# A change to a kernel

A Trainium2 kernel in raw Bass. Each change is traced through the code before it is run; then its result is given, and at the end why.

## The inputs

The reference program's inputs, by name, type and shape:

~~~text
x: float32 [4, 256, 128]
ctx_768: float32 [4, 512, 96]
g_xattn: float32 [2]
g_ffn: float32 [2]
L0_xattn_Wq: float32 [128, 128]
L0_xattn_bq: float32 [128]
L0_xattn_Wk: float32 [96, 128]
L0_xattn_bk: float32 [128]
L0_xattn_Wv: float32 [96, 128]
L0_xattn_bv: float32 [128]
L0_ffn_w_gate: float32 [352, 128]
L0_ffn_w_up: float32 [352, 128]
L0_ffn_w_down: float32 [128, 352]
L1_xattn_Wq: float32 [128, 128]
L1_xattn_bq: float32 [128]
L1_xattn_Wk: float32 [96, 128]
L1_xattn_bk: float32 [128]
L1_xattn_Wv: float32 [96, 128]
L1_xattn_bv: float32 [128]
L1_xattn_W1: float32 [128, 256]
L1_xattn_b1: float32 [256]
L1_xattn_W2: float32 [256, 128]
L1_xattn_b2: float32 [128]
L1_ffn_Wr: float32 [128, 8]
L1_ffn_W1: float32 [8, 128, 512]
L1_ffn_b1: float32 [8, 512]
L1_ffn_W2: float32 [8, 512, 128]
L1_ffn_b2: float32 [8, 128]
~~~

## The kernel

This version passes the check below. Parts that the changes do not touch are left out, as marked.

~~~python
from contextlib import ExitStack
import concourse.bass as bass
from concourse import mybir
ALU = mybir.AluOpType
ACT = mybir.ActivationFunctionType
AX_X = mybir.AxisListType.X
F32 = mybir.dt.float32
BF16 = mybir.dt.bfloat16
I32 = mybir.dt.int32
U32 = mybir.dt.uint32
P = 128
B, LQ, D = 4, 256, 128
LK, DT = 512, 96
NT = LQ // P
NC = LK // P
H, DH = 16, 8
HG, NG = 4, 4
FI = 352
QB = 16
E, F = 8, 512
# ... lines 21 to 26 left out
H_RING = 2
FC = F // P
# ... lines 29 to 32 left out
STACK = len(Q_PARTS) * DH
FILL = 112
ROWS = FILL + 3
FIRST = FILL - STACK
PAY = 2 * D + 4
TOKEN, GATE, X3 = D, D + 1, D + 4
BLANKS = 13
BLANK_AT = [(0, "hqT0"), (0, "cT"), (0, "q1"), (1, "s0"), (1, "gate0"), (1, "hqT0"), (1, "cT"), (1, "q1"), (2, "aT"),
# ... lines 41 to 47 stand in the diff
        (16, 46, 119, 277, "k1"), (19, 69, 131, 247, "s1"), (14, 61, 398, 634, "w_out"),
        (20, 67, 123, 415, "k1_rest"), (18, 80, 140, 283, "v1"), (21, 81, 137, 268, "pT1"),
        (24, 68, 124, 433, "k1_mid"), (22, 82, 141, 278, "pv1"), (25, 31, 47, 117, "w_turn"),
        (23, 106, 226, 489, "k1_last"), (15, 64, 169, 536, "k1_store"),],
    "B": [
        (34, 84, 154, 285, "b_stat"), (37, 90, 149, 288, "b_ln"), (40, 99, 200, 294, "xq_amax"),
        (42, 102, 205, 305, "xq_inv"), (43, 103, 213, 314, "xq_exp"), (44, 104, 215, 318, "xq_magic"),
        (45, 105, 216, 320, "xq_add"), (49, 107, 219, 330, "xq_sub"), (50, 100, 228, 351, "xqT"),
# ... lines 56 to 112 left out
        self.sem, self.names, self.made = sem, names, 0
        self.at = {n: i + 1 for i, n in enumerate(names)}
        assert len(self.at) == len(names)
    def step(self, b, name):
        self.made += 1
        assert self.made == b * len(self.names) + self.at[name], (b, name, self.made)
        return self.sem, 1
    def after(self, b, name):
        return self.sem, b * len(self.names) + self.at[name]
def ln_names(p):
    return [f"{p}_stat0", f"{p}_stat1", f"{p}_mv0", f"{p}_mv1"]
def root_names(p):
# ... lines 125 to 134 stand in the diff
K_PARTS_MADE, Q_PARTS_MADE = ["k1r", "k1c"], ["q1r", "q1c"]
B_PE = ["xqT", "gate0", "up0", "gate1", "up1", "hqT0", "down0", "hqT1", "down1", "cT", "q1"]
B_ACT = ["xqT", "th0", "th1", "hqT0", "hqT1", "c_ln0", "c_ln1", "cT", "q1", "q1a"]
B_DVE = [f"{n}{t}" for t in range(NT) for n in ("u", "h")] + ["x20", "x21"] + ln_names("c")
# ... lines 139 to 152 left out
def flamingo_kernel(nc, a):
    out = a["out"]
    with ExitStack() as ctx:
        def sb(name, shape, dt=F32):
            return ctx.enter_context(nc.sbuf_tensor(name, shape, dt))
        def pb(name, shape, dt=F32):
            return ctx.enter_context(nc.psum_tensor(name, shape, dt))
        def sem(name):
            return ctx.enter_context(nc.semaphore(name))
# ... lines 162 to 164 left out
        ident = sb("ident", [P, P])
# ... lines 166 to 177 left out
        wq0 = sb("wq0", [P, P])
        wk0 = sb("wk0", [DT + 1, P])
# ... lines 180 to 183 left out
        bq = sb("bq", [P, 1])
        bqs = sb("bqs", [P, 2])
# ... lines 186 to 191 left out
        guT = sb("guT", [P, 2 * FI])
        downT = sb("downT", [P, 3 * D])
# ... lines 194 to 199 left out
        b1_tiles = sb("b1_tiles", [P, TILES * FC])
        w2e = sb("w2e", [P, E * F])
# ... lines 202 to 208 stand in the diff
        v0 = sb("v0", [P, NC * D])
        v_all = sb("v_all", [P, B * NC * D])
        v_live = sb("v_live", [P, NC * H * 32])
# ... lines 212 to 217 left out
        ln_a = sb("ln_a", [P, LQ])
        ln_b = sb("ln_b", [P, LQ])
# ... lines 220 to 226 stand in the diff
        rt0 = sb("rt0", [P, NT])
        p0 = sb("p0", [P, LK])
        p0T = sb("p0T", [P, LK])
        x1_all = sb("x1_all", [P, B * LQ])
        NH = NT * FI
# ... lines 232 to 239 left out
        xqT = sb("xqT", [P, LQ])
        th = sb("th", [P, FI])
        u = sb("u", [P, FI])
        hid = sb("hid", [P, NT * FI])
        hq = hid
        hqT = sb("hqT", [P, 3 * P])
        x2 = x_in
# ... lines 247 to 249 left out
        qs = sb("qs", [ROWS, NG * HG * LQ], BF16)
        ks = sb("ks", [ROWS, NG * HG * LK], BF16)
# ... lines 252 to 256 left out
        pT = sb("pT", [P, 2 * HG * NC * LQ])
        qw_in, w_norm, w_exp, w_add = (pT[:, i * NQW:(i + 1) * NQW] for i in range(4))
        at = [4 * NQW]
        def room(n, dt=F32):
            w = n if dt == F32 else n // 2
            at[0] += w
            r = pT[:, at[0] - w:at[0]]
            return r if dt == F32 else r.bitcast(dt)
        w_amax, w_scale, w_bump, w_inv = (room(NQW // QB) for _ in range(4))
# ... lines 266 to 271 stand in the diff
        o1 = sb("o1", [P, LQ])
        oT = sb("oT", [P, LQ])
        hT = sb("hT", [P, 2 * LQ])
        x2b = sb("x2b", [P, LQ])
        pay = sb("pay", [P, NT * PAY])
# ... lines 277 to 306 left out
        xg = pT[:, 0:TILES * PAY]
        eo = pT[:, TILES * PAY:o]
        xgT = pT[:, o:o + XT_RING * P]
        ehT = pT[:, o + XT_RING * P:o + XT_RING * P + H_RING * F]
# ... lines 311 to 325 stand in the diff
        rdve, rpool, ract = Steps(sem("r_dve"), R_DVE), Steps(sem("r_pool"), R_POOL), Steps(sem("r_act"), ["b_ln0", "b_ln1"])
        hdve, hpool = Steps(sem("h_dve"), H_DVE), Steps(sem("h_pool"), H_POOL)
        k1_parts, k1_mid = Steps(sem("k1_parts_made"), K_PARTS_MADE), Steps(sem("k1_mid_made"), ["k1b"])
        q1_parts, q1_mid = Steps(sem("q1_parts_made"), Q_PARTS_MADE), Steps(sem("q1_mid_made"), ["q1b"])
        scores, maxima = Steps(sem("scores_ready"), SCORES), Steps(sem("maxima_ready"), SCORES)
        splits, turned = Steps(sem("maxima_split"), SPLITS), Steps(sem("maxima_turned"), GROUPS)
        copied = Steps(sem("maxima_copied"), GROUPS)
        scoresT, probs = Steps(sem("scoresT_ready"), UNITS), Steps(sem("probs_ready"), UNITS)
        values, ou_ready = Steps(sem("values_ready"), GROUPS), Steps(sem("ou_ready"), GROUPS)
        x2b_ready, live = Steps(sem("x2b_ready"), ["x2b"]), Steps(sem("v_live_ready"), ["live"])
        tpe, tact = Steps(sem("tail_pe"), T_PE), Steps(sem("tail_act"), T_ACT)
        dact = Steps(sem("d_act"), D_ACT)
        tdve, tpool = Steps(sem("tail_dve"), T_DVE), Steps(sem("tail_pool"), T_POOL)
        ctx_loaded, x_loaded, x_rest_loaded = sem("ctx_loaded"), sem("x_loaded"), sem("x_rest_loaded")
        wk_loaded, wv_loaded, wq_loaded, w1_loaded, w_loaded = (sem("wk_loaded"), sem("wv_loaded"), sem("wq_loaded"),
                                                                sem("w1_loaded"), sem("w_loaded"))
        qw_loaded, ew_loaded, b12_loaded = sem("qw_loaded"), sem("ew_loaded"), sem("b12_loaded")
        g_loaded, b2_loaded = sem("g_loaded"), sem("b2_loaded")
        ones_done, consts = sem("ones_done"), sem("consts")
# ... lines 345 to 350 stand in the diff
        set_dve, set_act, set_pe = sem("set_dve"), sem("set_act"), sem("set_pe")
        w_dve, tg_ready, perm_ready, bq1_ready, bqs_ready = (sem("w_dve"), sem("tg_ready"),
                                                                       sem("perm_ready"), sem("bq1_ready"),
                                                                       sem("bqs_ready"))
# ... lines 355 to 406 left out
        def _(sp):
# ... lines 408 to 452 left out
            def ctxT(b):
                if 0 < b < B - 1:
                    sp.wait_ge(*ape.after(b, "ctxT"))
                    load_ctx(sp, b + 1)
            def k1_store(b):
                sp.wait_ge(*k1_parts.after(b, "k1c"))
                p = r3(k1p[:, :], 3)
                store_parts(sp, b, k_parts, (p, p[:, 0:2, :], p[:, 0:1, :]), LK, kp_stored)
            def q1_store(b):
                sp.wait_ge(*q1_parts.after(b, "q1c"))
                p = r3(q1p[:, :], 3)
# ... lines 464 to 476 stand in the diff
                def f(b):
                    sp.wait_ge(*copied.after(b, f"g{g}"))
                    sp.dma_start(stacked(qs, g, LQ, FILL, ROWS),
                                 nmT[:, g * LQ:(g + 1) * LQ]).then_inc(nm_loaded[g], 16)
                return f
            def b2_in(b):
                if b == B - 1:
                    sp.wait_ge(*live.after(b, "live"))
# ... lines 485 to 493 left out
        def mm(o, l, r, start=True, stop=True, **k):
            return nc.tensor.matmul(o, l, r, start=start, stop=stop, **k)
        def mm4(o, l, r, start=True, stop=True):
            for j in range(4):
                last = nc.tensor.matmul(o[32 * j:32 * j + 32, :], l[:, 32 * j:32 * j + 32], r, start=start, stop=stop,
                                        skip_group_check=True)
            return last
        def transposes(o, i, n, w=P):
            for c in range(n):
                last = nc.tensor.transpose(o[:, c * P:(c + 1) * P], i[:, c * w:(c + 1) * w], ident[:, :])
            return last
        def keep_busy(n):
            for _ in range(n):
                mm(psG[:, :], onesb[:, :], k1p[:, 0:LK])
        BUSY = {"oT0": 1, "oT1": 2, "outT": 2, "w1": 1, "w2": 3, "dT": 10, "logit": 1, "rank": 4}
        def pe_steps(pe):
            s = {}
            def step(name):
                return lambda f: s.__setitem__(name, f)
            @step("ctxT")
# ... lines 514 to 531 stand in the diff
                    pe.wait_ge(perm_ready, 2)
                pe.wait_ge(*kv_act.after(b, "v0"))
                mm4(psX[:, :], wk1[:, :], ctxT[:, :]).then_inc(*kv_pe.step(b, "k1"))
            for name, w in (("v0", wv0), ("v1", wv1)):
                @step(name)
# ... lines 537 to 577 stand in the diff
                    return
                pe.wait_ge(w_dve, 10)
                transposes(psA, w_add, 4).then_inc(set_pe, 1)
                transposes(psA[:, 512:1024], w_add[:, 512:1024], 2).then_inc(set_pe, 1)
                for c in range(3):
                    w = min(P, FI - c * P)
                    last = nc.tensor.transpose(psB[0:w, c * P:(c + 1) * P], w_add[:, 6 * D + c * P:6 * D + c * P + w],
                                               ident[:, :])
                last.then_inc(set_pe, 1)
            @step("xqT")
            def _(b):
                if b:
                    pe.wait_ge(*bact.after(b - 1, "q1a"))
                pe.wait_ge(*rpool.after(b, "xq_out"))
                transposes(psG, xq, NT).then_inc(*bpe.step(b, "xqT"))
            for t in range(NT):
                @step(f"gate{t}")
# ... lines 595 to 613 stand in the diff
                def _(b, t=t):
# ... lines 615 to 624 stand in the diff
            def _(b):
                pe.wait_ge(*bact.after(b, "cT"))
                mm4(psG[:, 0:LQ], wq1[:, :], ln_cT[:, :]).then_inc(*bpe.step(b, "q1"))
            for g in range(NG):
                for i in range(8):
# ... lines 630 to 643 left out
                    def _(b, g=g, i=i):
# ... lines 645 to 654 left out
                        for c in range(2):
                            o = (n % 2) * 512 + c * LQ
                            cc = 2 * (i % 2) + c
                            last = mm(psA[:, o:o + LQ], stacked(ks, g, LK)[:, j * LK + cc * P:j * LK + (cc + 1) * P],
# ... lines 659 to 661 left out
                def _(b, g=g):
# ... lines 663 to 670 left out
                    for t in range(NT):
                        c0 = (g * NT + t) * 3 * HG
                        last = nc.tensor.transpose(bankb[0:3 * HG, t * P:(t + 1) * P], nmp[:, c0:c0 + 3 * HG],
# ... lines 674 to 676 left out
                def _(b, g=g):
# ... lines 678 to 686 left out
                    for c in range(NC):
                        for j in range(HG):
                            v = v_live[:, (c * H + HG * g + j) * 32:(c * H + HG * g + j + 1) * 32]
                            o = (((g % 2) * HG + j) * NC + c) * LQ
                            last = mm(psC[32 * j:32 * j + 32, 0:LQ], v, pT[:, o:o + LQ], c == 0, c == NC - 1,
# ... lines 692 to 709 left out
            def _(b):
                pe.wait_ge(*tdve.after(b, "o1"))
                transposes(psX, o1, NT).then_inc(*tpe.step(b, "outT"))
# ... lines 713 to 835 left out
        def act_ln(act, b, p, n, src, dst, steps, pool):
            act.wait_ge(*pool.after(b, f"{p}_shift"))
            for t in range(NT):
                o = n * NT + t
                nc.scalar.activation(dst(t), src(t), ACT.Identity, bias=shift[:, o:o + 1],
                                     scale=rstd[:, o:o + 1]).then_inc(*steps.step(b, f"{p}_ln{t}"))
        def act_steps(act):
            s = {}
            def step(name):
                return lambda f: s.__setitem__(name, f)
# ... lines 846 to 848 left out
            def _(b):
                act_ln(act, b, "a", 0, tile(x_in, b * LQ), tile(ln_a), aact, apool)
            @step("b_ln")
            def _(b):
                if b:
                    act.wait_ge(*rpool.after(b - 1, "xq_norm"))
                act_ln(act, b, "b", 1, tile(x1_all, b * LQ), tile(ln_b), ract, rpool)
            @step("c_ln")
            def _(b):
                act_ln(act, b, "c", 2, tile(x2, b * LQ), tile(ln_c), bact, bpool)
            @step("d_ln")
# ... lines 860 to 877 stand in the diff
                act.wait_ge(*kv_pe.after(b, "k1"))
                if b:
                    act.wait_ge(*k1_parts.after(b - 1, "k1r"))
                    act.wait_ge(kp_stored, 48 * b)
                nc.scalar.copy(k1T[:, :], psX[:, :]).then_inc(*kv_act.step(b, "k1"))
                nc.scalar.copy(k1p[:, 0:LK], psX[:, :]).then_inc(*kv_act.step(b, "k1a"))
            @step("k1_mid")
            def _(b):
                act.wait_ge(*k1_parts.after(b, "k1r"))
                nc.scalar.copy(k1p[:, LK:2 * LK], k1r[:, :]).then_inc(*k1_mid.step(b, "k1b"))
            @step("q1_mid")
            def _(b):
                act.wait_ge(*q1_parts.after(b, "q1r"))
                nc.scalar.copy(q1p[:, LQ:2 * LQ], q1r[:, :]).then_inc(*q1_mid.step(b, "q1b"))
            @step("v1")
            def _(b):
                act.wait_ge(*kv_pe.after(b, "v1"))
                nc.scalar.copy(v_all[:, b * NC * D:(b + 1) * NC * D],
                               psX[:, :]).then_inc(*kv_act.step(b, "v1"))
            @step("aT")
            def _(b):
                act.wait_ge(*ape.after(b, "aT"))
                nc.scalar.copy(lnT[:, :], psD[:, 0:LQ]).then_inc(*aact.step(b, "aT"))
            @step("q0")
            def _(b):
# ... lines 903 to 931 stand in the diff
                    return
                act.wait_ge(set_pe, 1)
                nc.scalar.copy(guT[:, 0:512], psA[:, 0:512]).then_inc(set_act, 1)
                act.wait_ge(set_pe, 2)
                nc.scalar.copy(guT[:, 512:2 * FI], psA[:, 512:2 * FI]).then_inc(set_act, 1)
                act.wait_ge(set_pe, 3)
                nc.scalar.copy(downT[:, 0:2 * D], psB[:, 0:2 * D])
                nc.scalar.copy(downT[0:FI - 2 * P, 2 * D:3 * D], psB[0:FI - 2 * P, 2 * D:3 * D]).then_inc(set_act, 1)
            @step("xqT")
            def _(b):
                act.wait_ge(*bpe.after(b, "xqT"))
                nc.scalar.copy(xqT[:, :], psG[:, 0:LQ]).then_inc(*bact.step(b, "xqT"))
            @step("cT")
            def _(b):
                act.wait_ge(*bpe.after(b, "cT"))
                nc.scalar.copy(ln_cT[:, :], psG[:, 0:LQ]).then_inc(*bact.step(b, "cT"))
            @step("q1")
            def _(b):
# ... lines 950 to 955 left out
                for dst, name in ((q1T[:, :], "q1"), (q1p[:, 2 * LQ:3 * LQ], "q1a")):
                    nc.scalar.activation(dst, psG[:, 0:LQ], ACT.Identity, bias=bqs[:, 1:2],
                                         scale=float(DH) ** -0.5).then_inc(*bact.step(b, name))
# ... lines 959 to 977 left out
            def _(b):
                act.wait_ge(*tpe.after(b, "outT"))
                nc.scalar.copy(oT[:, :], psX[:, 0:LQ]).then_inc(*tact.step(b, "outT"))
            @step("w1")
            def _(b):
                act.wait_ge(*tpe.after(b, "w1"))
                for c in range(2):
                    nc.scalar.activation(hT[:, c * LQ:(c + 1) * LQ], psX[:, c * LQ:(c + 1) * LQ], ACT.Relu,
                                         bias=ff_b1[:, c:c + 1]).then_inc(*tact.step(b, f"h{c}"))
            @step("dT")
            def _(b):
                act.wait_ge(*tpe.after(b, "dT"))
                nc.scalar.copy(dT[:, :], psX[:, 0:LQ]).then_inc(*tact.step(b, "dT"))
            @step("route")
            def _(b):
                act.wait_ge(*tpool.after(b, "d_rs"))
                act.wait_ge(*tdve.after(b, "lsub"))
                for t in range(NT):
                    nc.scalar.activation(lexp[:, t * E:(t + 1) * E], lsub[:, t * E:(t + 1) * E], ACT.Exp,
                                         scale=rstd[:, 3 * NT + t:3 * NT + t + 1]).then_inc(*tact.step(b, f"lexp{t}"))
# ... lines 998 to 1056 left out
        def quant_shares(dve, s, names, steps, pool, p, src, n, o, before=None):
            ob, nb = o // QB, n // QB
            amax, scale, bump, inv = (x[:, ob:ob + nb] for x in (q_amax, q_scale, q_bump, q_inv))
            norm, exp, add = (x[:, o:o + n] for x in (q_norm, q_exp, q_add))
# ... lines 1061 to 1088 left out
        def dve_steps(dve):
            s = {}
            def step(name):
                return lambda f: s.__setitem__(name, f)
            def x(b, t):
                return x_in[:, b * LQ + t * P:b * LQ + (t + 1) * P]
            def x1(b, t):
                return x1_all[:, b * LQ + t * P:b * LQ + (t + 1) * P]
            @step("a_stat")
            def _(b):
                if b < 2:
                    dve.wait_ge(x_loaded if b == 0 else x_rest_loaded, 16)
                dve_stat(dve, b, adve, "a", lambda t: x(b, t), 0)
# ... lines 1102 to 1138 stand in the diff
                    dve.wait_ge(*tpe.after(b, f"oT{t}"))
                    o = psX[:, :].rearrange("p (h e) -> p h e", e=32)
                    nc.vector.reciprocal(orc[:, t * H:(t + 1) * H].rearrange("p (h o) -> p h o", o=1),
                                         o[:, :, DH:DH + 1]).then_inc(*tdve.step(b, f"orc{t}"))
                    dve.wait_ge(*tdve.after(b, f"orc{t}"))
                    nc.vector.tensor_tensor(r3(o1[:, t * D:(t + 1) * D], H), o[:, :, 0:DH],
# ... lines 1145 to 1151 stand in the diff
                if b:
                    dve.wait_ge(*hpool.after(b - 1, "hq1_out"))
            parts = ("amax", "inv", "exp", "magic", "add", "sub")
            quant_shares(dve, s, [f"xq_{x}" for x in parts], rdve, rpool, "xq", ln_b[:, :], LQ, 0, rows_ready)
            for t in range(NT):
                quant_shares(dve, s, [f"hq_{x}{t}" for x in parts], hdve, hpool, f"hq{t}", hid[:, t * FI:(t + 1) * FI], FI,
                             t * FI, lambda b, t=t: dve.wait_ge(*bdve.after(b, f"h{t}")))
            @step("c_stat")
            def _(b):
                dve.wait_ge(*bdve.after(b, "x21"))
                dve_stat(dve, b, bdve, "c", lambda t: x2[:, b * LQ + t * P:b * LQ + (t + 1) * P], 2)
# ... lines 1163 to 1191 left out
            def _(b):
                if b:
                    return
                w_step(nc.vector.tensor_tensor(w_add, w_norm, w_exp, ALU.add))
            @step("w_sub")
            def _(b):
                if b:
                    return
                w_step(nc.vector.tensor_tensor(w_add, w_add, w_exp, ALU.subtract))
# ... lines 1201 to 1229 left out
            pv = r3(pay[:, :], NT)
# ... lines 1231 to 1235 left out
            def _(b):
                dve.wait_ge(*tpe.after(b, "w2"))
# ... lines 1238 to 1243 stand in the diff
            def _(b):
                dve_stat(dve, b, tdve, "d", lambda t: pay[:, t * PAY + X3:t * PAY + X3 + D], 3)
            @step("logit")
            def _(b):
                dve.wait_ge(*tpe.after(b, "logit"))
                nc.vector.tensor_reduce(lmx[:, :], lg, AX_X, ALU.max).then_inc(*tdve.step(b, "lmx"))
            @step("equal")
            def _(b):
                dve.wait_ge(*tdve.after(b, "lmx"))
                nc.vector.tensor_tensor(r3(leq[:, :], NT), lg, wide(lmx[:, :], E),
                                        ALU.is_ge).then_inc(*tdve.step(b, "leq"))
# ... lines 1255 to 1262 left out
            def _(b):
                dve.wait_ge(*tdve.after(b, "lrank"))
                nc.vector.tensor_reduce(lfirst[:, :], r3(lrank[:, :], NT), AX_X,
                                        ALU.max).then_inc(*tdve.step(b, "lfirst"))
# ... lines 1267 to 1274 left out
            def _(b):
                dve.wait_ge(*tact.after(b, "lexp1"))
                nc.vector.tensor_reduce(lsum[:, :], r3(lexp[:, :], NT), AX_X, ALU.add).then_inc(*tdve.step(b, "lsum"))
# ... lines 1278 to 1298 left out
        def dve_tile(dve, k):
# ... lines 1300 to 1302 left out
            gate = slot(xg, k, PAY)[:, GATE:GATE + 1]
            nc.vector.scalar_tensor_tensor(slot(eo, k, D), b2_all[:, bass.ds(e * D, D)], gate,
                                           slot(xg, k, PAY)[:, X3:X3 + D], ALU.mult, ALU.add).then_inc(e_base, 1)
            dve.wait_ge(e_base, k + 1)
            dve.wait_ge(e_down, k + 1)
            nc.vector.scalar_tensor_tensor(slot(eo, k, D), down_bank(k), gate, slot(eo, k, D), ALU.mult, ALU.add
# ... lines 1309 to 1327 stand in the diff
                if b == 0:
                    dve.wait_ge(bq1_ready, 1)
                    nc.vector.tensor_scalar(bqs[:, 1:2], psB[:, 512:513], float(DH) ** -0.5, None,
                                            ALU.mult).then_inc(bqs_ready, 1)
                    nc.vector.tensor_copy(b1T[:, :], psB[:, 520:520 + FC * E]).then_inc(bias_dve2, 1)
                    dve.wait_ge(w_loaded, 16 * 6)
                    nc.vector.scalar_tensor_tensor(wrc[:, :], psB[:, 560:560 + E], -1.0 / D, wr[:, :], ALU.mult,
                                                   ALU.add).then_inc(wr_centred, 1)
# ... lines 1336 to 1421 left out
        def pool_out(pool, b, steps, dsteps, p, dst, n, o=0):
# ... lines 1423 to 1427 left out
        def pool_steps(pool):
            s = {}
            def step(name):
                return lambda f: s.__setitem__(name, f)
            @step("k1_rest")
            def _(b):
                pool.wait_ge(*kv_act.after(b, "k1a"))
                nc.gpsimd.tensor_tensor(k1r[:, :], k1T[:, :], k1p[:, 0:LK],
                                        ALU.subtract).then_inc(*k1_parts.step(b, "k1r"))
            @step("k1_last")
            def _(b):
                pool.wait_ge(*k1_mid.after(b, "k1b"))
                nc.gpsimd.tensor_tensor(k1p[:, 2 * LK:3 * LK], k1r[:, :], k1p[:, LK:2 * LK],
                                        ALU.subtract).then_inc(*k1_parts.step(b, "k1c"))
            @step("q1_rest")
            def _(b):
                pool.wait_ge(*bact.after(b, "q1a"))
                nc.gpsimd.tensor_tensor(q1r[:, :], q1T[:, :], q1p[:, 2 * LQ:3 * LQ],
                                        ALU.subtract).then_inc(*q1_parts.step(b, "q1r"))
            @step("q1_last")
            def _(b):
# ... lines 1449 to 1454 stand in the diff
            @step("b_stat")
            def _(b):
                pool_rstd(pool, b, "b", 1, rpool, rdve)
            @step("xq_inv")
            def _(b):
                pool_norm(pool, b, rpool, rdve, "xq", ln_b[:, :], LQ)
            @step("xq_sub")
            def _(b):
                if b:
                    pool.wait_ge(*bpe.after(b - 1, "xqT"))
                pool_out(pool, b, rpool, rdve, "xq", xq[:, :], LQ)
            for t in range(NT):
                @step(f"hq_inv{t}")
                def _(b, t=t):
                    pool_norm(pool, b, hpool, hdve, f"hq{t}", hid[:, t * FI:(t + 1) * FI], FI, t * FI)
                @step(f"hq_sub{t}")
                def _(b, t=t):
                    pool_out(pool, b, hpool, hdve, f"hq{t}", hq[:, t * FI:(t + 1) * FI], FI, t * FI)
            @step("c_stat")
            def _(b):
                pool_rstd(pool, b, "c", 2, bpool, bdve)
# ... lines 1476 to 1486 left out
            def _(b):
                pool.wait_ge(*kv_act.after(b, "v1"))
# ... lines 1489 to 1495 stand in the diff
            @step("x2b")
            def _(b):
                pool.wait_ge(*bdve.after(b, "x21"))
# ... lines 1499 to 1506 left out
            def _(b):
                pool_rstd(pool, b, "d", 3, tpool, tdve)
# ... lines 1509 to 1525 left out
        def _(pool):
            def const(i):
                i.then_inc(consts, 1)
                pool.wait_ge(consts, len(made) + 1)
                made.append(1)
# ... lines 1531 to 1542 left out
            const(nc.gpsimd.memset(neg_one[:, :], -1.0))
            const(nc.gpsimd.iota(first_w[:, :], [[0, NT], [-1, E]], base=E, channel_multiplier=0,
                                 allow_small_or_imprecise_dtypes=True))
            const(nc.gpsimd.iota(region_base[:, :], [[0, NT], [REGION, E]], base=0, channel_multiplier=0,
                                 allow_small_or_imprecise_dtypes=True))
            const(nc.gpsimd.iota(token_id[:, :], [[P, B * NT]], base=0, channel_multiplier=1))
            const(nc.gpsimd.iota(tile_no[:, :], [[1, TILES], [0, E]], base=0, channel_multiplier=0,
# ... lines 1550 to 1555 stand in the diff
            s = pool_steps(pool)
# ... lines 1557 to 1586 left out
~~~

## The check

Each version is built for the chip and then run in the instruction-level simulator with its race detector on. The run must end, and the outputs must be finite and agree with the reference within bounds. A version can fail by a data race, a semaphore race, a deadlock, NaN or inf, wrong values, a read of memory that it has not written, or a refusal by the build. The simulator fills memory that was never written with NaN and refuses most reads of bytes that still belong to an earlier tile.

## Change 1, to the kernel above

~~~diff
--- before.py
+++ after.py
@@ -41,7 +41,9 @@
             (2, "s0"), (2, "gate0"), (2, "gate1"), (2, "hqT0")]
 PLACES = {
     "A": [
-        (1, 32, 87, 148, "ctxT"), (3, 38, 92, 158, "k0"), (2, 36, 85, 175, "a_stat"), (4, 41, 93, 184, "a_ln"),
+        (0.1, 0.11, 0.12, 0.13, "merge"), (0.2, 0.21, 0.22, 0.23, "merge2"),
+        (4.1, 4.11, 4.12, 4.13, "clear_v"), (4.2, 4.21, 4.22, 4.23, "clear_q"), (4.3, 4.31, 4.32, 4.33, "clear_k"),
+        (1, 32, 87, 148, "ctxT"), (2, 36, 85, 175, "a_stat"), (4, 41, 93, 184, "a_ln"),
         (5, 48, 95, 190, "aT"), (0, 26, 28, 29, "w_scale"), (6, 51, 101, 203, "q0"), (7, 27, 177, 612, "w_norm"),
         (9, 54, 110, 224, "s0"), (8, 30, 62, 544, "w_magic"), (10, 39, 98, 165, "v0"), (11, 56, 112, 233, "pT0"),
         (12, 33, 136, 466, "w_add"), (17, 60, 122, 240, "pv0"), (13, 217, 298, 346, "w_sub"),
@@ -125,10 +127,11 @@
     return [f"{p}_ve", f"{p}_neg", f"{p}_rs", f"{p}_shift"]
 def quant_names(p):
     return [f"{p}_amax", f"{p}_scale", f"{p}_bump", f"{p}_inv", f"{p}_exp", f"{p}_magic", f"{p}_add", f"{p}_sub"]
-A_PE = ["ctxT", "k0", "aT", "q0"] + [f"{n}{t}" for t in range(NT) for n in ("s", "pT", "pv")]
-A_ACT = ["ctxT", "k0", "a_ln0", "a_ln1", "aT", "q0"] + [f"{n}{t}" for t in range(NT) for n in ("p", "pT")]
+A_PE = ["ctxT", "aT", "q0"]
+A_ACT = ["ctxT", "a_ln0", "a_ln1", "aT", "q0"]
+HALF_PE, HALF_ACT, HALF_DVE = ["s", "pT", "pv"], ["p", "pT"], ["mx", "rs", "rt", "x1"]
 KV = ["v0", "k1", "v1"]
-A_DVE = (ln_names("a") + [f"{n}{t}" for t in range(NT) for n in ("mx", "rs", "rt", "x1")])
+A_DVE = ln_names("a")
 R_DVE = ln_names("b") + quant_names("xq")
 A_POOL = root_names("a")
 R_POOL = root_names("b") + ["xq_norm", "xq_out"]
@@ -202,7 +205,8 @@
         ctx_in = sb("ctx_in", [P, NC * DT])
         x_in = sb("x_in", [P, B * LQ])
         ctxT = sb("ctxT", [DT + 1, LK])
-        k0T = sb("k0T", [P, LK])
+        qk_t = sb("qk_t", [P, P + DT + 1])
+        qk_w = sb("qk_w", [P, P])
         k1T = sb("k1T", [P, LK])
         k1r = sb("k1r", [P, LK])
         k1p = sb("k1p", [P, 3 * LK], BF16)
@@ -220,7 +224,7 @@
         ln_c = sb("ln_c", [P, LQ])
         lnT = sb("lnT", [P, LQ])
         ln_cT = sb("ln_cT", [P, LQ])
-        q0T = sb("q0T", [P, LQ])
+        q0T = sb("q0T", [DT + 1, LQ])
         nmx0 = sb("nmx0", [P, NT])
         sum0 = sb("sum0", [P, NT])
         rs0 = sb("rs0", [P, NT])
@@ -266,6 +270,7 @@
         wq1_in, wk1_in = room(D), room(D)[0:DT + 1]
         bq1_in, bq1_row = room(D)[0:1], room(D)[0:1]
         b12 = room(F)[0:E]
+        p0_first, p0T_first = room(LK), room(LK)
         assert at[0] <= 2 * HG * NC * LQ
         ou = sb("ou", [P, NG * LQ])
         orc = sb("orc", [P, NT * H])
@@ -311,15 +316,28 @@
         b1_pick = q_norm[:, 0:TILES * FC * E]
         tg = sb("tg", [P, 4])
         PLAN = 14
-        CONSTS = 15
+        CONSTS = 16
         psA = pb("psA", [P, 2 * 512])
         psB = pb("psB", [P, 2 * 512])
         psC = pb("psC", [P, 512])
         psD = pb("psD", [P, 512])
         psG = pb("psG", [P, 512])
         psX = pb("psX", [P, 512])
+        def half(b, t):
+            return (psC, p0_first, p0T_first) if b == 0 and t else (psD, p0, p0T)
+        def gate_bank(b, t):
+            return psA[:, 512:512 + FI] if b == 0 and t else psG[:, 0:FI]
+        def up_of(b, t):
+            return (psB if t else psA)[:, 0:FI] if b == 0 else psG[:, 0:FI]
+        def hq_bank(b, t):
+            return psA[:, 512:1024] if b == 0 and t else psG
+        def down_of(b, t):
+            return psA[:, 0:D] if b == 0 and t else psG[:, 0:D]
         ape, aact = Steps(sem("a_pe"), A_PE), Steps(sem("a_act"), A_ACT)
         adve, apool = Steps(sem("a_dve"), A_DVE), Steps(sem("a_pool"), A_POOL)
+        hape = [Steps(sem(f"a_half_pe{t}"), HALF_PE) for t in range(NT)]
+        haact = [Steps(sem(f"a_half_act{t}"), HALF_ACT) for t in range(NT)]
+        hadve = [Steps(sem(f"a_half_dve{t}"), HALF_DVE) for t in range(NT)]
         bpe, bact = Steps(sem("b_pe"), B_PE), Steps(sem("b_act"), B_ACT)
         bdve, bpool = Steps(sem("b_dve"), B_DVE), Steps(sem("b_pool"), B_POOL)
         kv_pe, kv_act = Steps(sem("kv_pe"), KV), Steps(sem("kv_act"), ["v0", "k1", "k1a", "v1"])
@@ -345,6 +363,8 @@
         kp_stored, qp_stored = sem("kp_stored"), sem("qp_stored")
         qk_loaded = [sem(f"qk_loaded{g}") for g in range(NG)]
         ks_ones, pad_ready, v_pad = sem("ks_ones"), sem("pad_ready"), sem("v_pad")
+        ones_row, merge_pe, merge_act = sem("ones_row"), sem("merge_pe"), sem("merge_act")
+        pay_clear = sem("pay_clear")
         stacks_cleared = sem("stacks_cleared")
         nm_loaded = [sem(f"nm_loaded{g}") for g in range(NG)]
         blank_ready, rows_blank, rows_scattered = sem("blank_ready"), sem("rows_blank"), sem("rows_scattered")
@@ -464,13 +484,11 @@
                 store_parts(sp, b, q_parts, (p, p[:, 1:3, :], p[:, 2:3, :]), LQ, qp_stored)
             def load_group(g):
                 def f(b):
-                    if g == 0:
-                        sp.wait_ge(kp_stored, 48 * (b + 1))
+                    sp.wait_ge(kp_stored, 48 * (b + 1))
                     if b:
                         sp.wait_ge(*scoresT.after(b - 1, f"e{g}_7"))
                     load_parts(sp, b, ks, k_parts, g, LK)
-                    if g == 0:
-                        sp.wait_ge(qp_stored, 48 * (b + 1))
+                    sp.wait_ge(qp_stored, 48 * (b + 1))
                     load_parts(sp, b, qs, q_parts, g, LQ)
                 return f
             def n_move(g):
@@ -514,18 +532,27 @@
             def _(b):
                 pe.wait_ge(ctx_loaded, 16 * b + 16)
                 if b:
-                    pe.wait_ge(*adve.after(b - 1, "x11"))
+                    pe.wait_ge(*hadve[0].after(b - 1, "x1"))
+                    pe.wait_ge(*hadve[1].after(b - 1, "x1"))
                 for c in range(NC):
                     last = nc.tensor.transpose(psD[0:DT, c * P:(c + 1) * P],
                                                ctx_in[:, c * DT:(c + 1) * DT], ident[:, :])
                 last.then_inc(*ape.step(b, "ctxT"))
-            @step("k0")
-            def _(b):
-                if b == 0:
-                    pe.wait_ge(wk_loaded, 32)
-                    pe.wait_ge(v_pad, 1)
-                pe.wait_ge(*aact.after(b, "ctxT"))
-                mm4(psD[:, :], wk0[:, :], ctxT[:, :]).then_inc(*ape.step(b, "k0"))
+            @step("merge")
+            def _(b):
+                if b:
+                    return
+                pe.wait_ge(wk_loaded, 32)
+                pe.wait_ge(wq_loaded, 32)
+                nc.tensor.transpose(psG[:, 0:P], wq0[:, :], ident[:, :])
+                nc.tensor.transpose(psG[:, P:P + DT + 1], wk0[:, :], ident[0:DT + 1, 0:DT + 1]).then_inc(merge_pe, 1)
+            @step("merge2")
+            def _(b):
+                if b:
+                    return
+                pe.wait_ge(merge_act, 1)
+                mm(psG[:, 256:256 + DT + 1], qk_t[:, 0:P], qk_t[:, P:P + DT + 1])
+                mm(psG[0:DT + 1, 384:385], qk_t[:, P:P + DT + 1], bq[:, :]).then_inc(merge_pe, 1)
             @step("k1")
             def _(b):
                 if b == 0:
@@ -537,41 +564,52 @@
                 def _(b, name=name, w=w):
                     if b == 0:
                         pe.wait_ge(wv_loaded, 64)
+                        pe.wait_ge(ones_row, 1)
                     if name == "v1":
                         pe.wait_ge(*kv_act.after(b, "k1a"))
-                    elif b:
-                        pe.wait_ge(*kv_act.after(b - 1, "v1"))
+                    else:
+                        pe.wait_ge(*aact.after(b, "ctxT"))
+                        if b:
+                            pe.wait_ge(*kv_act.after(b - 1, "v1"))
                     for c in range(NC):
                         last = mm4(psX[:, c * D:(c + 1) * D], ctxT[:, c * P:(c + 1) * P], w[:, :])
                     last.then_inc(*kv_pe.step(b, name))
             @step("aT")
             def _(b):
-                pe.wait_ge(*aact.after(b, "k0"))
+                pe.wait_ge(*aact.after(b, "ctxT"))
                 pe.wait_ge(*aact.after(b, "a_ln1"))
                 transposes(psD, ln_a, NT).then_inc(*ape.step(b, "aT"))
             @step("q0")
             def _(b):
                 if b == 0:
-                    pe.wait_ge(wq_loaded, 32)
+                    pe.wait_ge(merge_act, 2)
                 pe.wait_ge(*aact.after(b, "aT"))
-                mm4(psD[:, 0:LQ], wq0[:, :], lnT[:, :]).then_inc(*ape.step(b, "q0"))
+                mm4(psD[:, 0:LQ], qk_w[:, :], lnT[:, :]).then_inc(*ape.step(b, "q0"))
             for t in range(NT):
                 @step(f"s{t}")
                 def _(b, t=t):
-                    pe.wait_ge(*(aact.after(b, "q0") if t == 0 else adve.after(b, "x10")))
-                    mm4(psD[:, :], q0T[:, t * P:(t + 1) * P], k0T[:, :]).then_inc(*ape.step(b, f"s{t}"))
+                    if b == 0:
+                        pe.wait_ge(ones_row, 1)
+                    if b == 0 or t == 0:
+                        pe.wait_ge(*aact.after(b, "q0"))
+                    else:
+                        pe.wait_ge(*hadve[0].after(b, "x1"))
+                    mm4(half(b, t)[0][:, :], q0T[0:DT + 1, t * P:(t + 1) * P],
+                        ctxT[:, :]).then_inc(*hape[t].step(b, "s"))
                 @step(f"pT{t}")
                 def _(b, t=t):
-                    pe.wait_ge(*aact.after(b, f"p{t}"))
-                    transposes(psD, p0, NC).then_inc(*ape.step(b, f"pT{t}"))
+                    bank, p, _ = half(b, t)
+                    pe.wait_ge(*haact[t].after(b, "p"))
+                    transposes(bank, p, NC).then_inc(*hape[t].step(b, "pT"))
                 @step(f"pv{t}")
                 def _(b, t=t):
-                    if t == 0:
+                    bank, _, pt = half(b, t)
+                    if t == 0 or b == 0:
                         pe.wait_ge(*kv_act.after(b, "v0"))
-                    pe.wait_ge(*aact.after(b, f"pT{t}"))
+                    pe.wait_ge(*haact[t].after(b, "pT"))
                     for c in range(NC):
-                        last = mm4(psD[:, 0:D], p0T[:, c * P:(c + 1) * P], v0[:, c * D:(c + 1) * D], c == 0, c == NC - 1)
-                    last.then_inc(*ape.step(b, f"pv{t}"))
+                        last = mm4(bank[:, 0:D], pt[:, c * P:(c + 1) * P], v0[:, c * D:(c + 1) * D], c == 0, c == NC - 1)
+                    last.then_inc(*hape[t].step(b, "pv"))
             @step("w_turn")
             def _(b):
                 if b:
@@ -595,19 +633,21 @@
                 def _(b, t=t):
                     if b == 0 and t == 0:
                         pe.wait_ge(set_act, 3)
-                    pe.wait_ge(*(bact.after(b, "xqT") if t == 0 else bdve.after(b, "h0")))
-                    mm4(psG[:, 0:FI], xqT[:, t * P:(t + 1) * P], guT[:, 0:FI]).then_inc(*bpe.step(b, f"gate{t}"))
+                    pe.wait_ge(*(bact.after(b, "xqT") if t == 0 or b == 0 else bdve.after(b, "h0")))
+                    mm4(gate_bank(b, t), xqT[:, t * P:(t + 1) * P], guT[:, 0:FI]).then_inc(*bpe.step(b, f"gate{t}"))
                 @step(f"up{t}")
                 def _(b, t=t):
-                    pe.wait_ge(*bdve.after(b, f"u{t}"))
-                    mm4(psG[:, 0:FI], xqT[:, t * P:(t + 1) * P], guT[:, FI:2 * FI]).then_inc(*bpe.step(b, f"up{t}"))
+                    if b:
+                        pe.wait_ge(*bdve.after(b, f"u{t}"))
+                    mm4(up_of(b, t), xqT[:, t * P:(t + 1) * P], guT[:, FI:2 * FI]).then_inc(*bpe.step(b, f"up{t}"))
                 @step(f"hqT{t}")
                 def _(b, t=t):
                     pe.wait_ge(*hpool.after(b, f"hq{t}_out"))
-                    pe.wait_ge(*bdve.after(b, "h1" if t == 0 else "x20"))
+                    if b:
+                        pe.wait_ge(*bdve.after(b, "h1" if t == 0 else "x20"))
                     for c in range(3):
                         w = min(P, FI - c * P)
-                        last = nc.tensor.transpose(psG[0:w, c * P:(c + 1) * P],
+                        last = nc.tensor.transpose(hq_bank(b, t)[0:w, c * P:(c + 1) * P],
                                                    hq[:, t * FI + c * P:t * FI + c * P + w], ident[:, :])
                     last.then_inc(*bpe.step(b, f"hqT{t}"))
                 @step(f"down{t}")
@@ -615,10 +655,12 @@
                     pe.wait_ge(*bact.after(b, f"hqT{t}"))
                     for c in range(3):
                         w = min(P, FI - c * P)
-                        last = mm4(psG[:, 0:D], hqT[0:w, c * P:(c + 1) * P], downT[0:w, c * D:(c + 1) * D], c == 0, c == 2)
+                        last = mm4(down_of(b, t), hqT[0:w, c * P:(c + 1) * P], downT[0:w, c * D:(c + 1) * D], c == 0, c == 2)
                     last.then_inc(*bpe.step(b, f"down{t}"))
             @step("cT")
             def _(b):
+                if b == 0:
+                    pe.wait_ge(*bdve.after(b, "x20"))
                 pe.wait_ge(*bact.after(b, "c_ln1"))
                 transposes(psG, ln_c, NT).then_inc(*bpe.step(b, "cT"))
             @step("q1")
@@ -860,18 +902,32 @@
             def _(b):
                 act_ln(act, b, "d", 3, lambda t: pay[:, t * PAY + X3:t * PAY + X3 + D],
                        lambda t: pay[:, t * PAY:t * PAY + D], dact, tpool)
-            for name, dst in (("ctxT", ctxT[0:DT, :]), ("k0", k0T[:, :])):
-                @step(name)
-                def _(b, name=name, dst=dst):
-                    act.wait_ge(*ape.after(b, name))
-                    if name == "ctxT" and b:
-                        act.wait_ge(*kv_pe.after(b - 1, "v1"))
-                    nc.scalar.copy(dst, psD[0:dst.shape[0], :]).then_inc(*aact.step(b, name))
+            @step("ctxT")
+            def _(b):
+                act.wait_ge(*ape.after(b, "ctxT"))
+                if b:
+                    act.wait_ge(*kv_pe.after(b - 1, "v1"))
+                    act.wait_ge(*hape[1].after(b - 1, "s"))
+                nc.scalar.copy(ctxT[0:DT, :], psD[0:DT, :]).then_inc(*aact.step(b, "ctxT"))
+            @step("merge")
+            def _(b):
+                if b:
+                    return
+                act.wait_ge(merge_pe, 1)
+                nc.scalar.copy(qk_t[:, :], psG[:, 0:P + DT + 1]).then_inc(merge_act, 1)
+            @step("merge2")
+            def _(b):
+                if b:
+                    return
+                act.wait_ge(merge_pe, 2)
+                act.wait_ge(consts, CONSTS)
+                nc.scalar.copy(qk_w[:, 0:DT + 1], psG[:, 256:256 + DT + 1]).then_inc(merge_act, 1)
             @step("v0")
             def _(b):
                 act.wait_ge(*kv_pe.after(b, "v0"))
                 if b:
-                    act.wait_ge(*ape.after(b - 1, "pv1"))
+                    act.wait_ge(*hape[0].after(b - 1, "pv"))
+                    act.wait_ge(*hape[1].after(b - 1, "pv"))
                 nc.scalar.copy(v0[:, :], psX[:, :]).then_inc(*kv_act.step(b, "v0"))
             @step("k1")
             def _(b):
@@ -903,29 +959,36 @@
                 act.wait_ge(*ape.after(b, "q0"))
                 if b == 0:
                     act.wait_ge(bqs_ready, 1)
-                nc.scalar.activation(q0T[:, :], psD[:, 0:LQ], ACT.Identity, bias=bqs[:, 0:1],
+                nc.scalar.activation(q0T[:, :], psD[0:DT + 1, 0:LQ], ACT.Identity, bias=bqs[0:DT + 1, 0:1],
                                      scale=float(D) ** -0.5).then_inc(*aact.step(b, "q0"))
             for t in range(NT):
                 @step(f"s{t}")
                 def _(b, t=t):
-                    act.wait_ge(*adve.after(b, f"mx{t}"))
-                    act.wait_ge(*ape.after(b, f"s{t}"))
-                    nc.scalar.activation(p0[:, :], psD[:, :], ACT.Exp, bias=nmx0[:, t:t + 1],
-                                         accum_out=sum0[:, t:t + 1]).then_inc(*aact.step(b, f"p{t}"))
+                    bank, p, _ = half(b, t)
+                    act.wait_ge(*hadve[t].after(b, "mx"))
+                    act.wait_ge(*hape[t].after(b, "s"))
+                    nc.scalar.activation(p[:, :], bank[:, :], ACT.Exp, bias=nmx0[:, t:t + 1],
+                                         accum_out=sum0[:, t:t + 1]).then_inc(*haact[t].step(b, "p"))
                 @step(f"pT{t}")
                 def _(b, t=t):
-                    act.wait_ge(*ape.after(b, f"pT{t}"))
-                    nc.scalar.copy(p0T[:, :], psD[:, :]).then_inc(*aact.step(b, f"pT{t}"))
+                    bank, _, pt = half(b, t)
+                    act.wait_ge(*hape[t].after(b, "pT"))
+                    nc.scalar.copy(pt[:, :], bank[:, :]).then_inc(*haact[t].step(b, "pT"))
                 @step(f"gate{t}")
                 def _(b, t=t):
                     act.wait_ge(*bpe.after(b, f"gate{t}"))
-                    nc.scalar.activation(th[:, :], psG[:, 0:FI], ACT.Tanh, scale=0.5).then_inc(*bact.step(b, f"th{t}"))
+                    if b == 0 and t:
+                        act.wait_ge(*bdve.after(b, "u0"))
+                    nc.scalar.activation(th[:, :], gate_bank(b, t), ACT.Tanh, scale=0.5).then_inc(*bact.step(b, f"th{t}"))
                 @step(f"hqT{t}")
                 def _(b, t=t):
                     act.wait_ge(*bpe.after(b, f"hqT{t}"))
-                    nc.scalar.copy(hqT[:, 0:2 * P], psG[:, 0:2 * P])
+                    if b == 0 and t:
+                        act.wait_ge(*bpe.after(b, "down0"))
+                    bank = hq_bank(b, t)
+                    nc.scalar.copy(hqT[:, 0:2 * P], bank[:, 0:2 * P])
                     nc.scalar.copy(hqT[0:FI - 2 * P, 2 * P:3 * P],
-                                   psG[0:FI - 2 * P, 2 * P:3 * P]).then_inc(*bact.step(b, f"hqT{t}"))
+                                   bank[0:FI - 2 * P, 2 * P:3 * P]).then_inc(*bact.step(b, f"hqT{t}"))
             @step("w_turn")
             def _(b):
                 if b:
@@ -1102,37 +1165,39 @@
             for t in range(NT):
                 @step(f"s{t}")
                 def _(b, t=t):
-                    dve.wait_ge(*ape.after(b, f"s{t}"))
-                    nc.vector.tensor_reduce(nmx0[:, t:t + 1], psD[:, :], AX_X, ALU.max,
-                                            negate=True).then_inc(*adve.step(b, f"mx{t}"))
+                    dve.wait_ge(*hape[t].after(b, "s"))
+                    nc.vector.tensor_reduce(nmx0[:, t:t + 1], half(b, t)[0][:, :], AX_X, ALU.max,
+                                            negate=True).then_inc(*hadve[t].step(b, "mx"))
                 @step(f"pv{t}")
                 def _(b, t=t):
-                    dve.wait_ge(*aact.after(b, f"p{t}"))
-                    nc.vector.reciprocal(rs0[:, t:t + 1], sum0[:, t:t + 1]).then_inc(*adve.step(b, f"rs{t}"))
-                    if b == 0 and t == 0:
+                    dve.wait_ge(*haact[t].after(b, "p"))
+                    nc.vector.reciprocal(rs0[:, t:t + 1], sum0[:, t:t + 1]).then_inc(*hadve[t].step(b, "rs"))
+                    if b == 0:
                         dve.wait_ge(tg_ready, 1)
-                    dve.wait_ge(*adve.after(b, f"rs{t}"))
+                    dve.wait_ge(*hadve[t].after(b, "rs"))
                     nc.vector.tensor_tensor(rt0[:, t:t + 1], rs0[:, t:t + 1], tg[:, 0:1],
-                                            ALU.mult).then_inc(*adve.step(b, f"rt{t}"))
-                    dve.wait_ge(*adve.after(b, f"rt{t}"))
-                    dve.wait_ge(*ape.after(b, f"pv{t}"))
-                    nc.vector.scalar_tensor_tensor(x1(b, t), psD[:, 0:D], rt0[:, t:t + 1], x(b, t),
-                                                   ALU.mult, ALU.add).then_inc(*adve.step(b, f"x1{t}"))
+                                            ALU.mult).then_inc(*hadve[t].step(b, "rt"))
+                    dve.wait_ge(*hadve[t].after(b, "rt"))
+                    dve.wait_ge(*hape[t].after(b, "pv"))
+                    nc.vector.scalar_tensor_tensor(x1(b, t), half(b, t)[0][:, 0:D], rt0[:, t:t + 1], x(b, t),
+                                                   ALU.mult, ALU.add).then_inc(*hadve[t].step(b, "x1"))
                 @step(f"gate{t}")
                 def _(b, t=t):
                     dve.wait_ge(*bact.after(b, f"th{t}"))
-                    nc.vector.scalar_tensor_tensor(u[:, :], th[:, :], 1.0, psG[:, 0:FI], ALU.add,
+                    if b == 0 and t:
+                        dve.wait_ge(*bdve.after(b, "h0"))
+                    nc.vector.scalar_tensor_tensor(u[:, :], th[:, :], 1.0, gate_bank(b, t), ALU.add,
                                                    ALU.mult).then_inc(*bdve.step(b, f"u{t}"))
                 @step(f"up{t}")
                 def _(b, t=t):
                     dve.wait_ge(*bdve.after(b, f"u{t}"))
                     dve.wait_ge(*bpe.after(b, f"up{t}"))
-                    nc.vector.scalar_tensor_tensor(hid[:, t * FI:(t + 1) * FI], u[:, :], 0.5, psG[:, 0:FI],
+                    nc.vector.scalar_tensor_tensor(hid[:, t * FI:(t + 1) * FI], u[:, :], 0.5, up_of(b, t),
                                                    ALU.mult, ALU.mult).then_inc(*bdve.step(b, f"h{t}"))
                 @step(f"down{t}")
                 def _(b, t=t):
                     dve.wait_ge(*bpe.after(b, f"down{t}"))
-                    nc.vector.scalar_tensor_tensor(x2[:, b * LQ + t * P:b * LQ + (t + 1) * P], psG[:, 0:D], tg[:, 2:3],
+                    nc.vector.scalar_tensor_tensor(x2[:, b * LQ + t * P:b * LQ + (t + 1) * P], down_of(b, t), tg[:, 2:3],
                                                    x1(b, t), ALU.mult, ALU.add).then_inc(*bdve.step(b, f"x2{t}"))
                 @step(f"oT{t}")
                 def _(b, t=t):
@@ -1145,7 +1210,8 @@
                                             wide(orc[:, t * H:(t + 1) * H], DH), ALU.mult).then_inc(*tdve.step(b, f"o{t}"))
             @step("b_stat")
             def _(b):
-                dve.wait_ge(*adve.after(b, "x11"))
+                dve.wait_ge(*hadve[0].after(b, "x1"))
+                dve.wait_ge(*hadve[1].after(b, "x1"))
                 dve_stat(dve, b, rdve, "b", lambda t: x1(b, t), 1)
             def rows_ready(b):
                 dve.wait_ge(*ract.after(b, "b_ln1"))
@@ -1238,6 +1304,8 @@
                 dve.wait_ge(*x2b_ready.after(b, "x2b"))
                 if b:
                     dve.wait_ge(rows_scattered, 16 * NT * b)
+                else:
+                    dve.wait_ge(pay_clear, 1)
                 done(nc.vector.scalar_tensor_tensor(pv[:, :, X3:X3 + D], r3(psX[:, 0:LQ], NT), tg[:, 1:2],
                                                     r3(x2b[:, :], NT), ALU.mult, ALU.add), b, "x3")
             @step("d_stat")
@@ -1309,19 +1377,13 @@
                                            ).then_inc(e_out, 1)
         @block.vector
         def _(dve):
-            dve.memset(pay[:, :], 0.0)
+            nc.vector.memset(ctxT[DT:DT + 1, :], 1.0).then_inc(ones_row, 1)
             dve.memset(ones_rows[:, :], 1.0).then_inc(ones_done, 1)
-            nc.vector.memset(ctxT[DT:DT + 1, :], 1.0).then_inc(v_pad, 1)
-            nc.vector.memset(v_live[:, :], 0.0).then_inc(v_pad, 1)
-            dve.wait_ge(v_pad, 2)
-            nc.vector.memset(v_live[:, :].rearrange("p (n e) -> p n e", e=32)[:, :, DH:DH + 1], 1.0).then_inc(v_pad, 1)
             s = dve_steps(dve)
             def constants(b):
                 if b == 0:
-                    nc.vector.memset(qs[:, :], 0.0).then_inc(stacks_cleared, 1)
-                    nc.vector.memset(ks[:, :], 0.0).then_inc(stacks_cleared, 1)
-                    dve.wait_ge(wq_loaded, 32)
-                    nc.vector.tensor_scalar(bqs[:, 0:1], bq[:, 0:1], float(D) ** -0.5, None,
+                    dve.wait_ge(merge_pe, 2)
+                    nc.vector.tensor_scalar(bqs[0:DT + 1, 0:1], psG[0:DT + 1, 384:385], float(D) ** -0.5, None,
                                             ALU.mult).then_inc(bqs_ready, 1)
             def b12(b):
                 b12_step(b)
@@ -1449,6 +1511,23 @@
                 pool.wait_ge(*q1_mid.after(b, "q1b"))
                 nc.gpsimd.tensor_tensor(q1p[:, 0:LQ], q1r[:, :], q1p[:, LQ:2 * LQ],
                                         ALU.subtract).then_inc(*q1_parts.step(b, "q1c"))
+            @step("clear_v")
+            def _(b):
+                if b:
+                    return
+                nc.gpsimd.memset(v_live[:, :], 0.0).then_inc(v_pad, 1)
+                pool.wait_ge(v_pad, 1)
+                nc.gpsimd.memset(v_live[:, :].rearrange("p (n e) -> p n e", e=32)[:, :, DH:DH + 1],
+                                 1.0).then_inc(v_pad, 1)
+                nc.gpsimd.memset(pay[:, :], 0.0).then_inc(pay_clear, 1)
+            @step("clear_q")
+            def _(b):
+                if b == 0:
+                    nc.gpsimd.memset(qs[:, :], 0.0).then_inc(stacks_cleared, 1)
+            @step("clear_k")
+            def _(b):
+                if b == 0:
+                    nc.gpsimd.memset(ks[:, :], 0.0).then_inc(stacks_cleared, 1)
             @step("a_stat")
             def _(b):
                 pool_rstd(pool, b, "a", 0, apool, adve)
@@ -1489,7 +1568,7 @@
                 if b:
                     pool.wait_ge(*values.after(b - 1, "g3"))
                 else:
-                    pool.wait_ge(v_pad, 3)
+                    pool.wait_ge(v_pad, 2)
                 nc.gpsimd.tensor_copy(v_live[:, :].rearrange("p (n e) -> p n e", e=32)[:, :, 0:DH],
                                       v_all[:, b * NC * D:(b + 1) * NC * D].rearrange(
                                           "p (n e) -> p n e", e=DH)).then_inc(*live.step(b, "live"))
@@ -1550,6 +1629,7 @@
                                  allow_small_or_imprecise_dtypes=True))
             const(nc.gpsimd.iota(exp_no[:, :], [[0, TILES], [1, E]], base=0, channel_multiplier=0,
                                  allow_small_or_imprecise_dtypes=True))
+            const(nc.gpsimd.memset(qk_w[:, :], 0.0))
             const(nc.gpsimd.memset(blank[:, :], 0.0))
             nc.gpsimd.iota(blank[:, TOKEN:TOKEN + 1].bitcast(I32), [[0, 1]], base=T, channel_multiplier=0
                            ).then_inc(blank_ready, 1)
~~~

### Trace

1. Hunks, in order.
- PLACES gains merge, merge2, clear_v, clear_q and clear_k, and loses k0.
- A_PE, A_ACT and A_DVE are cut down; HALF_* lists feed per-half semaphores hape, haact and hadve.
- k0T goes; qk_t [128,225] and qk_w [128,128] come; q0T becomes [97,256].
- p0_first and p0T_first are carved from pT; CONSTS becomes 16.
- half, gate_bank, up_of, hq_bank and down_of choose banks for b=0.
- New semaphores: ones_row, merge_pe, merge_act, pay_clear.
- load_group waits for every g.
- PE, ACT and DVE steps are rewritten for the merged weight, the halves and the b=0 banks.
- x3 waits on pay_clear. Clears move from DVE to Pool. bqs column 0 reads psG. The v_pad target falls from 3 to 2. A qk_w memset joins the constants.

2. Does the merged algebra hold? `nc.tensor.transpose(psG[:, 0:P], wq0...)` gives wq0ᵀ, and the second transpose turns wk0 [97,128] into [128,97] with a 97×97 identity. The Trainium skill's TensorE page gives matmul as lhsT.T @ rhs. So `mm(psG[:, 256:353], qk_t[:, 0:P], qk_t[:, P:225])` is wq0·wk0ᵀ, [128,97], and the second mm is wk0·bq, [97,1]. Scores become (x·Wq·Wkᵀ + Wk·bq)·ctx with the ones row, the old product expanded. Scale D^-0.5 is applied once to the product in q0 and once to the bias in `constants`. Closed.

3. Are qk_w columns 97..127 written? mm4 reads four groups of 32, to column 127. `const(nc.gpsimd.memset(qk_w[:, :], 0.0))` writes them all, and ACT's `act.wait_ge(consts, CONSTS)` precedes its copy of columns 0:97. One const call was added and CONSTS rose by one. PE's q0 waits `merge_act, 2`. Closed.

4. Who orders the merge operands? PE waits wk_loaded 32 and wq_loaded 32; the old bqs code read bq after the same wq_loaded value. `ident` has no wait in merge, but the old first PE step, ctxT, had only ctx_loaded; the wait for ident, if any, stands in left-out lines. merge: PE raises merge_pe to 1, ACT copies 225 columns, merge_act 1, then PE raises merge_pe to 2. No cycle.

5. Can ACT and DVE meet in psG? After merge_pe 2, ACT reads psG[:,256:353] and DVE reads psG[0:97,384:385]. No printed wait orders the two, and they share a bank. The Trainium skill's PSUM page says simultaneous ACT and DVE reads of one bank × quadrant collide, read against read included. They overlap only if DVE is already parked at `constants` when merge_pe reaches 2. Where `constants` stands in the DVE order is left out. No bytes are written by either side, so this is a bank conflict at most and no ordinary data race. This stays open as a risk. Next writer of psG: xqT waits xq_out, which lies beyond bqs_ready, q0, both x1 and b_ln, so both reads are finished.

6. Is the ones row of ctxT written before reading? DVE memsets partition 96 with `then_inc(ones_row, 1)` first. v0 and s wait ones_row 1 at b=0; k1 follows v0 through kv_act. Later batches rewrite only rows 0:96. ACT's ctxT(b) waits v1(b-1) and `hape[1].after(b - 1, "s")`. The skill says matmuls complete in program order, so s1 covers s0. For b=1, s1 sits at 19 and ctxT at 32; for b=3, 131 and 148. Closed.

7. Step counters. ACT at b=1: ctxT 32, a_ln 41, aT 48, q0 51, matching A_ACT; b=3 is 148, 184, 190, 203. Per-half counters run s, pT, pv: t=1 at b=0 is 19, 21, 22. DVE counts mx, rs, rt, x1. `made == b * 3 + at` holds on PE, and the other two follow likewise.

8. Do the halves collide at b=0? t=0 uses psD, p0 and p0T; t=1 uses psC, p0_first and p0T_first. s1 waits q0 there, not x1, and its bank differs. pT1 follows haact[1] "p", pv1 follows "pT" and v0. At b=1, s1 writes psD and waits hadve[0] x1. ctxT(1) waits x1 of both halves, so psD is free. The next ACT write of v0 waits both pv. Closed.

9. Does the pT carving fit? w_add columns reach 6·128+352 = 1120, and qw_in, w_norm and w_exp are as wide. 4·1120 + 4·70 + 4·128 + 512 = 5784; two rooms of 512 give 6808, below 8192. Attention overwrites pT only after q1, which depends on c_ln and hence x11, after pv1 read p0T_first. k0T's 2048 bytes exceed the 1412 of qk_t and qk_w, so space falls in that place.

10. B at b=0. gate0 is in psG, up0 in psA bank 0, gate1 in psA bank 1, up1 in psB bank 0. gate0 waits set_act 3, so the weight copies from those banks are done. ACT's th1 waits u0 before overwriting th; DVE's u1 waits h0 before overwriting u. hqT0 returns to psG after hq0_out, beyond u0's read. hqT1 takes psA bank 1 after hq1_out, beyond u1's read. down1 takes psA columns 0:128, long after h0's read. hqT is overwritten only after `bpe.after(b, "down0")`. cT waits x20 before reusing psG. Scores use psA only after q1, hence after x21. Each reuse closes.

11. Clears on Pool. v_live: memset, wait v_pad 1, ones column to 2, and live waits 2. pay: memset raises pay_clear, and x3 waits 1 at b=0. stacks_cleared is still raised twice, qs first; its waiters are left out. Pool reaches 4.1 after a_stat at 2, which needs DVE's statistics. No printed DVE line before that depends on the clears, so no cycle is seen.

12. load_group's extra waits: kp_stored 48(b+1) for g=3. Could k1_store(b+1) help meet it early? ACT's k1(b+1) waits kp_stored 48(b+1) before making new parts, so the batches do not mix. Closed.

13. DVE blocks on merge_pe 2 where it once blocked on wq_loaded 32. PE's merge needs loads and `ident`, and ACT's merge only PE; ACT's consts wait needs Pool's opening constants. No DVE step is in that chain in the printed lines.

14. Weighing: reuse of memory is ordered everywhere printed, and shapes and values agree. The riskiest new access is DVE's read of psG column 384 beside ACT's merge2 copy. Its bytes are ordered by `dve.wait_ge(merge_pe, 2)`, but the shared bank is not separated. That gives a possible bank conflict, not a certain one. The forecast is a pass, with B as the main alternative.

Verdict before the run: it passes the check (chance of passing: 70 in 100).

### Result

The version failed with a data race.

~~~text
PsumBankConflict: PSUM bank conflict (core 0): DVE READ(psG) and the earlier Activation READ(psG) both use PSUM bank 6, partitions 0-31, and nothing orders them: the earlier instruction is Activation instruction #4 and engine DVE is only synchronized with Activation instructions through #3.
Prior Instruction I-3461 : ACT TensorCopy wait:S[consts]>=16 out=[dt.float32@qk_w_set:[[128, 128], [1, 97]]] in=[dt.float32@psG_set+256:[[512, 128], [1, 97]]]  update:S[merge_act]++1
Current Instruction I-4262 : DVE TensorScalarPtr wait:S[merge_pe]>=2 out=[dt.float32@bqs_set:[[2, 97], [1, 1]]] in=[dt.float32@psG_set+384:[[512, 97], [1, 1]], 0.08838834764831845] op0=AluOpType.mult reverse0=False op1=AluOpType.bypass reverse1=False apply_transpose=False is_tensor_scalar_addr=False is_scalar_tensor_tensor=False is_tensor_tensor_scan=False negate_second_output=False  update:S[bqs_ready]++1
~~~

## Trying a fix

Step 5 found this: the earlier Activation read, #4, is merge2's copy at `psG` column 256; the DVE read is `constants` at column 384. Both use bank 6, partitions 0-31, and DVE's `merge_pe` wait covers no ACT read. `constants` must also wait for merge2's `merge_act` increment.

~~~diff
--- before.py
+++ after.py
@@ -1384,4 +1384,5 @@
                 if b == 0:
                     dve.wait_ge(merge_pe, 2)
+                    dve.wait_ge(merge_act, 2)
                     nc.vector.tensor_scalar(bqs[0:DT + 1, 0:1], psG[0:DT + 1, 384:385], float(D) ** -0.5, None,
                                             ALU.mult).then_inc(bqs_ready, 1)
~~~

The second `merge_act` increment is carried by the `qk_w` copy itself, so the DVE read starts after that copy completes. The added wait depends on the merge and Pool's opening constants; no printed step of either needs `constants`, while q0's `bqs_ready` wait comes after merge2. Other printed bank reuse appears ordered. The main risk is a further fault that this first race hid, or a left-out dependency of the constants. Chance of passing: 80 in 100.

The patched version passed the check.

The pass confirms the added `merge_act` wait against the simulator and its race detector; the patched version was not run on a chip. The patch cures the fault and gives up the overlap of the two reads. Its "covers no ACT read" is false: `merge_pe` 2 covers merge's first copy, since PE waited `merge_act` 1; it misses merge2's. The kept `merge_pe` wait is now redundant, as ACT waited for 2 before copying.

## Why change 1 failed

The Trainium skill's PSUM page gives the deciding rule: two engines on one bank × quadrant at once collide, ScalarE read with VectorE read included, at disjoint columns too. Before the change DVE computed this bias from `bq` in SBUF, so no PSUM bank was shared. On hardware, overlapping reads can bring error status 1004 and mostly wrong data; whether they overlap in this kernel is not shown.

The trace in hindsight. Step 5 found the exact pair and the governing rule, then went wrong in the weighing: "They overlap only if DVE is already parked at `constants` when merge_pe reaches 2." It treated the conflict as a matter of timing, and even so it was too narrow: ACT's copy also waits `consts`, so it can start after `merge_pe` reaches 2, and a DVE that arrives later can still meet it. The check faults the pair because "nothing orders them". The left-out position of `constants` could have supplied an order only through an earlier DVE wait that covers the ACT copy, and the message shows that there was none.

Step 5 also wrote "at most and no ordinary data race", although the check reports an unordered PSUM bank conflict as a data race. Step 14 then called the shared bank "not separated" and still forecast a pass.

Step 13 is narrow but sound on deadlock. Recounted, steps 6, 7 and 9 hold: s1 at 19 against ctxT at 32, and 6808 columns of 8192. Step 4's deferral of `ident` was not what failed. The trace named no second fault, and the patched version's run showed none.

To carry over. When a change makes two engines touch the same PSUM bank and quadrant, check that a wait, direct or through other engines, orders one after the other's completion, even if both only read and their columns differ.
